# A change to a kernel

A Trainium2 kernel in Tile. Each change is traced through the code before it is run; then its result is given, and at the end why.

## The inputs

The reference program's inputs, by name, type and shape:

~~~text
L0_attn_a_x: float32 [8, 256, 128]
L0_attn_a_w_q: float32 [128, 64]
L0_attn_a_w_k: float32 [128, 64]
L0_attn_a_w_v1: float32 [128, 64]
L0_attn_a_w_v2: float32 [64, 128]
L0_attn_b_W_theta: float32 [32, 128]
L0_attn_b_W_phi: float32 [32, 128]
L0_attn_b_W_g: float32 [128, 128]
L0_ffn_router_w: float32 [8, 128]
L0_ffn_router_b: float32 [8]
L0_ffn_w1: float32 [8, 128, 512]
L0_ffn_b1: float32 [8, 512]
L0_ffn_w2: float32 [8, 512, 128]
L0_ffn_b2: float32 [8, 128]
L0_ffn_gamma: float32 [128]
L0_ffn_beta: float32 [128]
L1_attn_a_q_w: float32 [128, 128]
L1_attn_a_q_b: float32 [128]
L1_attn_a_k_w: float32 [128, 128]
L1_attn_a_k_b: float32 [128]
L1_attn_a_v_w: float32 [128, 256]
L1_attn_a_v_b: float32 [256]
L1_attn_a_g_w: float32 [128, 256]
L1_attn_a_g_b: float32 [256]
L1_attn_a_o_w: float32 [256, 128]
L1_attn_a_o_b: float32 [128]
L1_attn_b_Wq: float32 [128, 128]
L1_attn_b_Aq: float32 [128, 8]
L1_attn_b_Bq: float32 [8, 128]
L1_attn_b_Wk: float32 [128, 128]
L1_attn_b_Ak: float32 [128, 8]
L1_attn_b_Bk: float32 [8, 128]
L1_attn_b_Wv: float32 [128, 128]
L1_attn_b_Av: float32 [128, 8]
L1_attn_b_Bv: float32 [8, 128]
L1_attn_b_Wo: float32 [128, 128]
L1_attn_b_bo: float32 [128]
L1_ffn_w_gate: int32 [384, 128]
L1_ffn_w_up: int32 [384, 128]
L1_ffn_w_down: int32 [128, 384]
~~~

## The kernel

This version passes the check below.

~~~python
from contextlib import ExitStack
import numpy as np
import concourse.bass as bass
import concourse.tile as tile
from concourse import mybir
from concourse.masks import make_identity
from concourse._compat import with_exitstack
F32 = mybir.dt.float32
I32 = mybir.dt.int32
AF = mybir.ActivationFunctionType
ALU = mybir.AluOpType
AX = mybir.AxisListType
P = 128
B, S, D = 8, 256, 128
GROUPS = 4
NT = 4
N = NT * P
HEADS = 16
KDIM = 8
VDIM = 16
VONE = VDIM + 1
ONES = 16
EPS = 1e-5
MASKED = -1e30
PAIRS = [(b, h2) for b in range(2) for h2 in range(HEADS // 2)]
HEADS_NEXT = "heads"
TAIL = "tail"
@with_exitstack
def hybrid(ctx: ExitStack, tc: tile.TileContext, t: dict, out: bass.AP):
    nc = tc.nc
    const = ctx.enter_context(tc.tile_pool(name="const", bufs=1))
    work = ctx.enter_context(tc.tile_pool(name="work", bufs=2))
    work3 = ctx.enter_context(tc.tile_pool(name="work3", bufs=3))
    small = ctx.enter_context(tc.tile_pool(name="small", bufs=4))
    psum = ctx.enter_context(tc.tile_pool(name="psum", bufs=2, space=bass.MemoryType.PSUM))
    def two_banks():
        return psum.tile([P, 2, N], F32, tag="two", name="ps_two")
    def one_bank():
        return psum.tile([P, N], F32, tag="one", name="ps_one", bufs=3)
    def held_bank():
        return psum.tile([P, N], F32, tag="held", name="ps_held", bufs=1)
    def load(name, shape, src=None, dtype=F32):
        tl = const.tile(shape, dtype, tag=name, name=f"c_{name}")
        nc.sync.dma_start(tl, t[name] if src is None else src)
        return tl
    def load_row(name, n):
        tl = const.tile([P, n], F32, tag=name, name=f"c_{name}")
        nc.scalar.dma_start(tl, t[name].partition_broadcast(P))
        return tl
    x = []
    x_in = t["x"].rearrange("(g t p) d -> g p t d", p=P, t=NT)
    x_out = out.rearrange("b s d -> (b s) d").rearrange("(g t p) d -> g p t d", p=P, t=NT)
    for g in range(GROUPS):
        x.append(const.tile([P, NT, D], F32, tag=f"x{g}", name=f"x{g}"))
    nc.sync.dma_start(x[0], x_in[0])
    w_qkv1 = load("a_qkv1", [P, 3, 64])
    for g in range(1, GROUPS):
        nc.sync.dma_start(x[g], x_in[g])
    w_v2 = load("a_v2", [64, D])
    w1 = load("f_w1", [P, 512])
    w2 = load("f_w2", [P, 4, D], t["f_w2"].rearrange("(c p) d -> p c d", p=P))
    w_tpg = load("b_tpg", [P, 192])
    w_ret_qk = load("r_qk", [P, 4, P])
    rot_tab = load("r_tab", [P, 4, S])
    w_ret_vg = load("r_vg", [P, 512])
    w_ret_o = load("r_o", [P, 2, D], t["r_o"].rearrange("(c p) d -> p c d", p=P))
    wi_gate = load("g_gate", [P, 384], dtype=I32)
    wi_up = load("g_up", [P, 384], dtype=I32)
    wi_down = load("g_down", [P, 3, D], t["g_down"].rearrange("(c p) d -> p c d", p=P), dtype=I32)
    w_lora = load("l_w", [P, 3, P])
    lora_a = load("l_a", [8, 3, P])
    lora_b = load("l_b", [8, 3, P])
    w_lora_o = load("l_o", [P, D])
    b1 = const.tile([P, 4], F32, tag="f_b1", name="c_f_b1")
    nc.scalar.dma_start(b1, t["f_b1"])
    b2 = load_row("f_b2", D)
    gamma = load_row("f_gamma", D)
    beta = load_row("f_beta", D)
    b_ret_qk = const.tile([P, 4], F32, tag="r_qkb", name="c_r_qkb")
    nc.scalar.dma_start(b_ret_qk, t["r_qkb"])
    b_ret_vg = load_row("r_vgb", 512)
    b_ret_o = load_row("r_ob", D)
    b_lora_o = load_row("l_ob", D)
    ident = const.tile([P, P], F32, tag="ident", name="ident")
    make_identity(nc, ident)
    minus_half = const.tile([P, 32], F32, tag="mhalf", name="mhalf")
    nc.gpsimd.memset(minus_half, -0.5)
    causal_add = const.tile([P, 3, P], F32, tag="causal_add", name="causal_add")
    nc.gpsimd.memset(causal_add, 0.0)
    causal_mul = const.tile([P, 1, P], F32, tag="causal_mul", name="causal_mul")
    nc.gpsimd.memset(causal_mul, 1.0)
    for c in (0, 2):
        nc.gpsimd.affine_select(
            out=causal_add[:, c, :], in_=causal_add[:, c, :], compare_op=ALU.is_ge,
            fill=MASKED, base=0, pattern=[[-1, P]], channel_multiplier=1,
        )
    nc.gpsimd.affine_select(
        out=causal_mul[:, 0, :], in_=causal_mul[:, 0, :], compare_op=ALU.is_ge,
        fill=0.0, base=0, pattern=[[1, P]], channel_multiplier=-1,
    )
    chunk_mul = const.tile([P, 64], F32, tag="chunk_mul", name="chunk_mul")
    for e in range(2):
        half = slice(64 * e, 64 * e + 64)
        nc.gpsimd.tensor_copy(chunk_mul[half, :], causal_mul[half, 0, half])
    causal_add = causal_add.rearrange("p a b -> p (a b)")
    own_head = const.tile([P, HEADS, VONE], F32, tag="own_head", name="own_head")
    nc.gpsimd.memset(own_head, 1.0)
    for step, base in ((-KDIM, 0), (KDIM, KDIM - 1)):
        nc.gpsimd.affine_select(
            out=own_head, in_=own_head, compare_op=ALU.is_ge, fill=0.0, base=base,
            pattern=[[step, HEADS], [0, VONE]], channel_multiplier=1 if base == 0 else -1,
        )
    values32 = []
    for g in range(2):
        values32.append(const.tile([P, NT, HEADS, 32], F32, tag=f"v{g}", name=f"values32_{g}"))
        nc.gpsimd.memset(values32[g], 1.0)
    spreads = []
    for g in range(2):
        spreads.append(const.tile([P, 4, 2, N], F32, tag=f"spread{g}", name=f"spread{g}"))
        nc.gpsimd.memset(spreads[g][:, :, 0, :], 0.0)
        nc.gpsimd.memset(spreads[g][:, :, 1, :], 1.0)
    def dequantised(wi):
        w = wi.bitcast(F32)
        nc.vector.tensor_copy(w, wi)
        nc.vector.tensor_scalar_mul(w, w, float(np.float32(1.0 / 127.0)))
        return w
    def prepare_ffn_int():
        return (
            dequantised(wi_gate),
            dequantised(wi_up),
            dequantised(wi_down),
        )
    def prepare_lora():
        w = w_lora
        ps = one_bank()
        for i in range(3):
            nc.tensor.matmul(
                ps[:, i * P : (i + 1) * P], lora_a[:, i, :], lora_b[:, i, :], start=True, stop=True
            )
        nc.vector.scalar_tensor_tensor(
            w.rearrange("p i d -> p (i d)"), ps[:, : 3 * P], 2.0,
            w_lora.rearrange("p i d -> p (i d)"), ALU.mult, ALU.add,
        )
        nc.vector.tensor_scalar_mul(w[:, 0, :], w[:, 0, :], float(KDIM**-0.5))
        return w
    def centre_values():
        for w in (w_ret_vg, b_ret_vg):
            v = w[:, : HEADS * VDIM].rearrange("p (h d) -> p h d", h=HEADS)
            mean = const.tile([P, HEADS], F32, tag="r_mean", name="r_mean")
            nc.vector.tensor_reduce(mean, v, AX.X, ALU.add)
            nc.vector.scalar_tensor_tensor(
                v, spread_over(mean, VDIM), -1.0 / VDIM, v, ALU.mult, ALU.add
            )
    def flat(tl):
        return tl.rearrange("p a b -> p (a b)")
    def tokens(row, n):
        return row.unsqueeze(1).to_broadcast([P, n, row.shape[1]])
    def layernorm(src):
        stats = small.tile([P, NT, 6], F32, tag="ln_stats", name="ln_stats")
        mv = small.tile([P, NT, 2], F32, tag="ln_mv", name="ln_mv")
        rstd = small.tile([P, NT], F32, tag="ln_rstd", name="ln_rstd")
        y = work3.tile([P, NT, D], F32, tag="ln_y", name="ln_y")
        for i in range(NT):
            nc.vector.bn_stats(stats[:, i, :], src[:, i, :])
            nc.vector.bn_aggr(mv[:, i, :], stats[:, i, :])
        inverse_root(rstd, mv[:, :, 1], 1.0)
        yield
        for i in range(NT):
            nc.vector.tensor_scalar(
                y[:, i, :], src[:, i, :], mv[:, i, 0:1], rstd[:, i : i + 1], ALU.subtract, ALU.mult
            )
        return y
    def inverse_root(rstd, var, scale):
        nc.vector.tensor_scalar(rstd, var, scale, EPS, ALU.mult, ALU.add)
        nc.gpsimd.tensor_tensor(rstd, rstd, minus_half[:, : rstd.shape[1]], ALU.pow)
    def newton_root(r, a):
        t = small.tile(list(a.shape), F32, tag="root_t", name="root_t")
        nc.vector.tensor_scalar(
            t.bitcast(I32), a.bitcast(I32), 1, None, ALU.logical_shift_right
        )
        nc.vector.tensor_scalar(
            r.bitcast(I32), t.bitcast(I32), -1.0, float(0x5F3759DF), ALU.mult, ALU.add
        )
        for _ in range(3):
            nc.vector.tensor_tensor(t, r, r, ALU.mult)
            nc.vector.scalar_tensor_tensor(t, t, -0.5, a, ALU.mult, ALU.mult)
            nc.vector.scalar_tensor_tensor(r, t, 1.5, r, ALU.add, ALU.mult)
    def transposed(y):
        ps = one_bank()
        for i in range(NT):
            nc.tensor.transpose(ps[:, i * P : (i + 1) * P], y[:, i, :], ident)
        yT = work3.tile([P, N], F32, tag="yT", name="yT")
        nc.scalar.copy(yT, ps)
        yield
        return yT
    def normalised(g):
        y = yield from layernorm(x[g])
        return (yield from transposed(y))
    def add_row_to(g, row):
        nc.gpsimd.tensor_tensor(x[g], x[g], tokens(row, NT), ALU.add)
    def add_to(g, tiles, ps):
        xs = flat(x[g][:, tiles, :])
        nc.vector.tensor_tensor(xs, ps, xs, ALU.add)
    def causal_attention(g):
        yT = yield from normalised(g)
        qk = work.tile([64, 2, N], F32, tag="a_qk", name="a_qk")
        v1T = work.tile([64, N], F32, tag="a_v1T", name="a_v1T")
        ps = two_banks()
        for i in range(2):
            nc.tensor.matmul(ps[:64, i, :], w_qkv1[:, i, :], yT, start=True, stop=True)
        nc.vector.tensor_copy(qk, ps[:64])
        ps = one_bank()
        nc.tensor.matmul(ps[:64, :], w_qkv1[:, 2, :], yT, start=True, stop=True)
        nc.scalar.copy(v1T, ps[:64, :])
        yield
        values = work.tile([P, NT, D], F32, tag="values", name="a_values")
        ps = one_bank()
        for i in range(NT):
            nc.tensor.matmul(
                ps[:, i * P : (i + 1) * P], v1T[:, i * P : (i + 1) * P], w_v2, start=True, stop=True
            )
        nc.scalar.copy(flat(values), ps)
        yield
        for b in range(2):
            at = b * S
            blocks = ((0, 0, P), (P, P, 3 * P))
            ps = one_bank()
            for q0, lo, hi in blocks:
                nc.tensor.matmul(
                    ps[:, lo:hi], qk[:, 0, at + q0 : at + q0 + P], qk[:, 1, at : at + hi - lo],
                    start=True, stop=True,
                )
            s = work.tile([P, 3 * P], F32, tag="rows0", name="a_s")
            nc.vector.scalar_tensor_tensor(s, ps[:, : 3 * P], 0.125, causal_add, ALU.mult, ALU.add)
            nmax = small.tile([P, 2], F32, tag="a_nmax", name="a_nmax")
            sums = small.tile([P, 2], F32, tag="a_sums", name="a_sums")
            p = work.tile([P, 3 * P], F32, tag="rows1", name="a_p")
            for i, (q0, lo, hi) in enumerate(blocks):
                nc.vector.tensor_reduce(nmax[:, i : i + 1], s[:, lo:hi], AX.X, ALU.max, negate=True)
                nc.scalar.activation(
                    p[:, lo:hi], s[:, lo:hi], AF.Exp, bias=nmax[:, i : i + 1],
                    accum_out=sums[:, i : i + 1],
                )
            nc.vector.reciprocal(sums, sums)
            yield
            ps = held_bank()
            for i in range(3):
                nc.tensor.transpose(ps[:, i * P : (i + 1) * P], p[:, i * P : (i + 1) * P], ident)
            pT = work.tile([P, 3 * P], F32, tag="rows2", name="a_pT")
            nc.scalar.copy(pT, ps[:, : 3 * P])
            yield
            ps = one_bank()
            nc.tensor.matmul(ps[:, :P], pT[:, :P], values[:, 2 * b, :], start=True, stop=True)
            nc.tensor.matmul(
                ps[:, P:S], pT[:, P : 2 * P], values[:, 2 * b, :], start=True, stop=False
            )
            nc.tensor.matmul(
                ps[:, P:S], pT[:, 2 * P :], values[:, 2 * b + 1, :], start=False, stop=True
            )
            for i in range(2):
                xs = x[g][:, 2 * b + i, :]
                nc.vector.scalar_tensor_tensor(
                    xs, ps[:, i * P : (i + 1) * P], sums[:, i : i + 1], xs, ALU.mult, ALU.add
                )
    def linear_attention(g):
        yT = yield from normalised(g)
        thetaT = work.tile([32, N], F32, tag="b_thetaT", name="b_thetaT")
        ps = one_bank()
        nc.tensor.matmul(ps[:32, :], w_tpg[:, :32], yT, start=True, stop=True)
        nc.scalar.mul(thetaT, ps[:32, :], float(D**-0.5))
        pg = work.tile([P, NT, 160], F32, tag="rows3", name="b_pg")
        ps = two_banks()
        for i in range(NT):
            nc.tensor.matmul(
                ps[:, i // 2, (i % 2) * 160 : (i % 2) * 160 + 160], yT[:, i * P : (i + 1) * P],
                w_tpg[:, 32:], start=True, stop=True,
            )
        nc.vector.tensor_copy(pg.rearrange("p (a b) f -> p a (b f)", a=2), ps[:, :, :320])
        yield
        m = work.tile([32, 2, D], F32, tag="b_m", name="b_m")
        ps = one_bank()
        for b in range(2):
            for i in range(2):
                nc.tensor.matmul(
                    ps[:32, b * D : (b + 1) * D], pg[:, 2 * b + i, :32], pg[:, 2 * b + i, 32:],
                    start=(i == 0), stop=(i == 1),
                )
        nc.scalar.copy(flat(m), ps[:32, : 2 * D])
        yield
        ps = one_bank()
        for i in range(NT):
            nc.tensor.matmul(
                ps[:, i * D : (i + 1) * D], thetaT[:, i * P : (i + 1) * P], m[:, i // 2, :],
                start=True, stop=True,
            )
        add_to(g, slice(0, NT), ps)
    def ffn_relu(g):
        y = yield from layernorm(x[g])
        yT = yield from transposed(y)
        hT = work.tile([P, 4, N], F32, tag="hT", name="f_hT")
        for c2 in range(2):
            ps = two_banks()
            for k in range(2):
                c = 2 * c2 + k
                nc.tensor.matmul(ps[:, k, :], w1[:, c * P : (c + 1) * P], yT, start=True, stop=True)
            nc.scalar.activation(
                hT[:, 2 * c2, :], ps[:, 0, :], AF.Relu, bias=b1[:, 2 * c2 : 2 * c2 + 1]
            )
            nc.vector.tensor_scalar(
                hT[:, 2 * c2 + 1, :], ps[:, 1, :], b1[:, 2 * c2 + 1 : 2 * c2 + 2], 0.0,
                ALU.add, ALU.max,
            )
        nc.gpsimd.tensor_tensor(y, y, tokens(b2, NT), ALU.add)
        add_row_to(g, beta)
        yield
        ps = one_bank()
        for i in range(NT):
            for c in range(4):
                nc.tensor.matmul(
                    ps[:, i * D : (i + 1) * D], hT[:, c, i * P : (i + 1) * P], w2[:, c, :],
                    start=(c == 0), stop=(c == 3),
                )
        z = work.tile([P, NT, D], F32, tag="rows3", name="f_z")
        nc.vector.tensor_tensor(flat(z), ps, flat(y), ALU.add)
        yield
        zn = yield from layernorm(z)
        nc.gpsimd.tensor_tensor(zn, zn, tokens(gamma, NT), ALU.mult)
        nc.vector.tensor_tensor(flat(x[g]), flat(x[g]), flat(zn), ALU.add)
    def spread_heads(qk, g):
        spread = spreads[g % 2]
        for h in range(HEADS):
            i, j = h % 4, h // 4
            nc.sync.dma_start(
                spread[32 * i : 32 * i + KDIM, j, :, :], qk[KDIM * h : KDIM * (h + 1), :, :]
            )
        return spread
    def by_query(o):
        oT = work.tile([P, 2 * S], F32, tag="rows0", name="h_oT")
        nc.vector.tensor_copy(oT, o)
        ps = one_bank()
        for m in range(2):
            for j in range(2):
                nc.tensor.transpose(
                    ps[:, (2 * m + j) * P : (2 * m + j + 1) * P],
                    oT[:, j * S + m * P : j * S + (m + 1) * P], ident,
                )
        return ps.rearrange("p (h c) -> p h c", c=32)
    def of_heads(y, half):
        return y.rearrange("p (m h) d -> p m h d", m=2)[:, :, 8 * half : 8 * half + 8, :]
    def spread_over(a, n):
        return a.unsqueeze(2).to_broadcast([P, a.shape[1], n])
    def retention(g):
        yT = yield from normalised(g)
        add_row_to(g, b_ret_o)
        qk = work.tile([P, 2, N], F32, tag="qk", name="qk")
        for i in range(2):
            ps = two_banks()
            part = []
            for k in range(2):
                n = 2 * i + k
                nc.tensor.matmul(ps[:, k, :], w_ret_qk[:, n, :], yT, start=True, stop=True)
                r = work.tile([P, N], F32, tag=f"rows{k}", name=f"r_rot{k}")
                nc.vector.scalar_tensor_tensor(
                    r.rearrange("p (b s) -> p b s", b=2),
                    ps[:, k, :].rearrange("p (b s) -> p b s", b=2), b_ret_qk[:, n : n + 1],
                    tokens(rot_tab[:, n, :], 2), ALU.add, ALU.mult,
                )
                part.append(r)
            nc.gpsimd.tensor_tensor(qk[:, i, :], part[0], part[1], ALU.add)
        heads = spread_heads(qk, g)
        v = values32[g % 2]
        gate = work.tile([P, NT, 256], F32, tag="r_gate", name="r_gate")
        for i in range(NT):
            ps = one_bank()
            nc.tensor.matmul(ps, yT[:, i * P : (i + 1) * P], w_ret_vg, start=True, stop=True)
            nc.vector.tensor_tensor(
                v[:, i, :, :VDIM], ps[:, :256].rearrange("p (h d) -> p h d", h=HEADS),
                b_ret_vg[:, :256].rearrange("p (h d) -> p h d", h=HEADS), ALU.add,
            )
            nc.vector.tensor_tensor(gate[:, i, :], ps[:, 256:], b_ret_vg[:, 256:], ALU.add)
        nc.scalar.activation(flat(gate), flat(gate), AF.Silu)
        yield HEADS_NEXT
        def scores(b):
            s = work.tile([P, 4, 8, 64], F32, tag="hT", name="r_s")
            for i2 in range(2):
                ps = two_banks()
                for jt in range(8):
                    for e in range(2):
                        for k in range(2):
                            rows = slice(32 * (2 * i2 + k), 32 * (2 * i2 + k) + KDIM)
                            at = b * S + (jt % 2) * P + 64 * e
                            nc.tensor.matmul(
                                ps[64 * e : 64 * e + 64, k, 64 * jt : 64 * jt + 64],
                                heads[rows, jt // 2, 1, at : at + 64],
                                heads[rows, jt // 2, 0, at : at + 64], start=True, stop=True,
                            )
                nc.vector.tensor_tensor(
                    s[:, 2 * i2 : 2 * i2 + 2, :, :].rearrange("p i n q -> p (i n) q"),
                    ps.rearrange("p k (n q) -> p (k n) q", q=64), tokens(chunk_mul, 16), ALU.mult,
                )
            return s
        def states(b):
            ps = one_bank()
            for m in range(2):
                at = b * S + m * P
                nc.tensor.transpose(ps[:, m * P : (m + 1) * P], qk[:, 1, at : at + P], ident)
            k = work.tile([P, 2, P], F32, tag="l_y", name="r_k")
            nc.scalar.copy(flat(k), ps[:, : 2 * P])
            yield
            state = work.tile([P, 3, HEADS, VONE], F32, tag="r_state", name="r_state")
            for n, pieces in enumerate((((0, 64),), ((0, P),), ((0, P), (1, 64)))):
                ps = one_bank()
                for c, (m, rows) in enumerate(pieces):
                    nc.tensor.matmul(
                        ps[:, : HEADS * VONE], k[:rows, m, :], v[:rows, 2 * b + m, :, :VONE],
                        start=(c == 0), stop=(c == len(pieces) - 1),
                    )
                nc.vector.tensor_tensor(
                    state[:, n, :, :], ps[:, : HEADS * VONE].rearrange("p (h d) -> p h d", h=HEADS),
                    own_head, ALU.mult,
                )
            return state
        def weighted(b, s, state):
            o = work3.tile([P, 4, HEADS, VONE], F32, tag="probs", name="r_o", bufs=4)
            o, sq = o[:, :2, :, :], o[:, 2:, :, :]
            for m in range(2):
                ps = held_bank()
                for e in range(2):
                    if m + e > 0:
                        at = b * S + m * P + 64 * e
                        nc.tensor.matmul(
                            ps[64 * e : 64 * e + 64, : HEADS * VONE], qk[:, 0, at : at + 64],
                            state[:, 2 * m + e - 1, :, :], start=True, stop=False,
                        )
                for h in range(HEADS):
                    for e in range(2):
                        half = slice(64 * e, 64 * e + 64)
                        alone = m + e == 0
                        nc.tensor.matmul(
                            ps[half, VONE * h : VONE * (h + 1)], s[half, h % 4, h // 4 * 2 + m, :],
                            v[half, 2 * b + m, h, :VONE], start=alone,
                            stop=alone or h == HEADS - 1,
                        )
                of = ps[:, : HEADS * VONE]
                nc.scalar.copy(o[:, m, :, :].rearrange("p h d -> p (h d)"), of)
                nc.scalar.activation(
                    sq[:, m, :, :].rearrange("p h d -> p (h d)"), of, AF.Square
                )
            return o, sq
        def finished(b, o, sq):
            o, sq = (a.rearrange("p m h d -> p (m h) d") for a in (o, sq))
            stat = small.tile([P, 3, 2 * HEADS], F32, tag="r_stat", name="r_stat")
            den, var, root = (stat[:, n, :] for n in range(3))
            nc.vector.tensor_scalar(
                den, sq[:, :, VDIM], 1.0, float(VDIM * EPS), ALU.max, ALU.mult
            )
            nc.vector.tensor_reduce(var, sq[:, :, :VDIM], AX.X, ALU.add)
            nc.vector.tensor_tensor(var, var, den, ALU.add)
            newton_root(root, var)
            y = work.tile([P, 2 * HEADS, VDIM], F32, tag="rows2", name="r_y")
            nc.vector.scalar_tensor_tensor(
                y, o[:, :, :VDIM], float(VDIM**0.5), spread_over(root, VDIM), ALU.mult, ALU.mult
            )
            nc.gpsimd.tensor_tensor(flat(y), flat(y), flat(gate[:, 2 * b : 2 * b + 2, :]), ALU.mult)
            yield
            ps = one_bank()
            yf = flat(y)
            for c in range(2):
                for m in range(2):
                    nc.tensor.transpose(
                        ps[:, c * S + m * P : c * S + (m + 1) * P],
                        yf[:, m * 256 + c * P : m * 256 + (c + 1) * P], ident,
                    )
            oT = work.tile([P, 2, S], F32, tag="oT", name="r_oT")
            nc.scalar.copy(flat(oT), ps)
            yield
            ps = one_bank()
            for m in range(2):
                for c in range(2):
                    nc.tensor.matmul(
                        ps[:, m * D : (m + 1) * D], oT[:, c, m * P : (m + 1) * P], w_ret_o[:, c, :],
                        start=(c == 0), stop=(c == 1),
                    )
            add_to(g, slice(2 * b, 2 * b + 2), ps[:, : 2 * D])
        def sequence(b):
            s = scores(b)
            yield
            state = yield from states(b)
            yield
            o, sq = weighted(b, s, state)
            yield
            yield from finished(b, o, sq)
        first, second = sequence(0), sequence(1)
        next(first)
        yield
        next(first)
        going = [first, second]
        while going:
            yield
            going = [part for part in going if next(part, going) is not going]
    def ffn_silu(g, w_gate, w_up, w_down):
        yT = yield from normalised(g)
        hT = work.tile([P, 3, N], F32, tag="hT", name="g_hT")
        for c in range(3):
            ps = two_banks()
            cols = slice(c * P, (c + 1) * P)
            nc.tensor.matmul(ps[:, 0, :], w_gate[:, cols], yT, start=True, stop=True)
            nc.tensor.matmul(ps[:, 1, :], w_up[:, cols], yT, start=True, stop=True)
            nc.scalar.activation(hT[:, c, :], ps[:, 0, :], AF.Silu)
            nc.vector.tensor_tensor(hT[:, c, :], ps[:, 1, :], hT[:, c, :], ALU.mult)
            if c > 0:
                yield
        ps = one_bank()
        for i in range(NT):
            for c in range(3):
                nc.tensor.matmul(
                    ps[:, i * D : (i + 1) * D], hT[:, c, i * P : (i + 1) * P], w_down[:, c, :],
                    start=(c == 0), stop=(c == 2),
                )
        add_to(g, slice(0, NT), ps)
    def softmax_attention(g, w):
        yT = yield from normalised(g)
        add_row_to(g, b_lora_o)
        qk = work.tile([P, 2, N], F32, tag="qk", name="qk")
        ps = two_banks()
        for i in range(2):
            nc.tensor.matmul(ps[:, i, :], w[:, i, :], yT, start=True, stop=True)
        nc.scalar.copy(flat(qk), flat(ps))
        qk = spread_heads(qk, g)
        v = values32[g % 2]
        ps = one_bank()
        for i in range(NT):
            nc.tensor.matmul(
                ps[:, i * D : (i + 1) * D], yT[:, i * P : (i + 1) * P], w[:, 2, :],
                start=True, stop=True,
            )
        nc.scalar.copy(
            v[:, :, :, :KDIM].rearrange("p t h d -> p (t h) d"),
            ps.rearrange("p (n d) -> p n d", d=KDIM),
        )
        yield HEADS_NEXT
        def place(h):
            return slice(32 * (h % 4), 32 * (h % 4) + KDIM), h // 4
        def scores(b, h2):
            ps = two_banks()
            for m in range(2):
                for k in range(2):
                    rows, j = place(2 * h2 + k)
                    nc.tensor.matmul(
                        ps[:, k, m * S : (m + 1) * S],
                        qk[rows, j, 0, b * S + m * P : b * S + (m + 1) * P],
                        qk[rows, j, 1, b * S : (b + 1) * S], start=True, stop=True,
                    )
                yield
            h = 2 * h2 % 8
            nc.vector.tensor_reduce(
                nmax[b, h2 // 4][:, :, h : h + 2].rearrange("p m h -> p h m"),
                ps.rearrange("p k (m s) -> p k m s", m=2), AX.X, ALU.max, negate=True,
            )
        def beside_queries(b, half):
            ps = one_bank()
            nc.tensor.transpose(ps[:16, :P], flat(nmax.pop((b, half))), ident)
            rows = small.tile([16, P], F32, tag="l_rows", name="l_rows")
            nc.vector.tensor_copy(rows, ps[:16, :P])
            for m in range(2):
                for j in range(2):
                    nc.sync.dma_start(
                        qk[KDIM : P : 32, 2 * half + j, 0, b * S + m * P : b * S + (m + 1) * P],
                        rows[8 * m + 4 * j : 8 * m + 4 * j + 4, :],
                    )
        def weights(b, h2):
            ps = [one_bank() for _ in range(2)]
            for c in range(2):
                for k in range(2):
                    rows, j = place(2 * h2 + k)
                    rows = slice(rows.start, rows.start + 32)
                    nc.tensor.matmul(
                        ps[k][:, c * S : (c + 1) * S],
                        qk[rows, j, 1, b * S + c * P : b * S + (c + 1) * P],
                        qk[rows, j, 0, b * S : (b + 1) * S], start=True, stop=True,
                    )
                yield
            p = work3.tile([P, 2, N], F32, tag="probs", name="l_p", bufs=4)
            for k in range(2):
                nc.scalar.activation(p[:, k, :], ps[k], AF.Exp)
            return p
        def weighted(b, pairs, o):
            for c in range(2):
                for k in range(2):
                    for h2, p in pairs:
                        h = 2 * h2 + k
                        i, j = h % 4, h // 4
                        nc.tensor.matmul(
                            o[32 * i : 32 * (i + 1), (j % 2) * S : (j % 2 + 1) * S],
                            v[:, 2 * b + c, h, :], p[:, k, c * S : (c + 1) * S],
                            start=(c == 0), stop=(c == 1),
                        )
        def divided(o, y, half):
            ps = by_query(o)
            rsum = small.tile([P, 16], F32, tag="l_rsum", name="l_rsum")
            nc.vector.reciprocal(rsum, ps[:, :, ONES])
            nc.vector.tensor_tensor(
                of_heads(y, half), ps[:, :, :KDIM].rearrange("p (m h) d -> p m h d", m=2),
                spread_over(rsum, KDIM).rearrange("p (m h) d -> p m h d", m=2), ALU.mult,
            )
        def finished(b, y):
            ps = one_bank()
            yf = flat(y)
            for m in range(2):
                nc.tensor.transpose(ps[:, m * P : (m + 1) * P], yf[:, m * D : (m + 1) * D], ident)
            oT = work.tile([P, S], F32, tag="oT", name="l_oT")
            nc.scalar.copy(oT, ps[:, :S])
            yield
            ps = one_bank()
            for m in range(2):
                nc.tensor.matmul(
                    ps[:, m * D : (m + 1) * D], oT[:, m * P : (m + 1) * P], w_lora_o,
                    start=True, stop=True,
                )
            add_to(g, slice(2 * b, 2 * b + 2), ps[:, : 2 * D])
        LAG = 6
        nmax, made, ends = {}, [], []
        for n in range(len(PAIRS) + LAG + 2):
            first, second = None, None
            if n < len(PAIRS):
                b, h2 = PAIRS[n]
                if h2 % 4 == 0:
                    nmax[b, h2 // 4] = small.tile([P, 2, 8], F32, tag="l_nmax", name="l_nmax")
                first = scores(b, h2)
            if 0 <= n - LAG < len(PAIRS):
                second = weights(*PAIRS[(n - LAG) ^ 1])
            p = None
            for _ in range(3):
                for steps in (first, second):
                    try:
                        if steps is not None:
                            next(steps)
                    except StopIteration as stop:
                        p = stop.value if steps is second else p
            if n < len(PAIRS) and h2 % 4 == 3:
                beside_queries(b, h2 // 4)
            if len(made) == 2:
                b, h2 = PAIRS[n - LAG - 2]
                if h2 == 0:
                    y = work.tile([P, 2 * HEADS, KDIM], F32, tag="l_y", name="l_y")
                if h2 % 4 == 0:
                    o = held_bank()
                weighted(b, made, o)
                if h2 % 4 == 2:
                    divided(o, y, h2 // 4)
                if h2 == 6:
                    ends.append(finished(b, y))
                made = []
            if p is not None:
                made.append((PAIRS[(n - LAG) ^ 1][1], p))
            for end in ends:
                next(end, None)
            yield TAIL if n >= len(PAIRS) - 1 else None
        yield from ends[-1]
    def last(g, *w):
        yield from ffn_silu(g, *w)
        nc.sync.dma_start(x_out[g], x[g])
    def parts():
        for layer in (causal_attention, ffn_relu, linear_attention, ffn_relu):
            for g in range(GROUPS):
                yield g, layer(g)
        w_ffn = prepare_ffn_int()
        w_eff = prepare_lora()
        centre_values()
        for g in range(GROUPS):
            yield g, retention(g)
        for g in range(GROUPS):
            yield g, ffn_silu(g, *w_ffn)
        for g in range(GROUPS):
            yield g, softmax_attention(g, w_eff)
        for g in range(GROUPS):
            yield g, last(g, *w_ffn)
    todo = parts()
    upcoming = next(todo, None)
    active = {}
    while upcoming or active:
        while upcoming and len(active) < 2 and upcoming[0] not in active:
            active[upcoming[0]] = (upcoming[1], None)
            upcoming = next(todo, None)
        for g, (part, said) in list(active.items()):
            oldest = next(iter(active))
            if said == HEADS_NEXT and g != oldest and active[oldest][1] != TAIL:
                continue
            try:
                active[g] = (part, next(part))
            except StopIteration:
                del active[g]
def _retention_tables():
    idx = np.arange(S, dtype=np.float32)
    half = (1.0 / np.power(10000.0, np.linspace(0.0, 1.0, KDIM // 2))).astype(np.float32)
    angle = (idx[None, :] * np.repeat(half, 2)[:, None]).astype(np.float64)
    sign = np.where(np.arange(KDIM) % 2 == 0, -1.0, 1.0)[:, None]
    cos, sin = np.cos(angle), np.sin(angle) * sign
    m = np.arange(S, dtype=np.float64)
    tab = np.empty((HEADS, KDIM, 4, S))
    for h in range(HEADS):
        log_decay = np.log1p(-(2.0 ** (-5.0 - h)))
        norm = np.sqrt(np.cumsum(np.exp(m * log_decay)))
        of_q = np.exp(m * log_decay) / norm
        of_k = np.exp(-m * log_decay) * KDIM**-0.5
        for n, (f, r) in enumerate(((of_q, cos), (of_q, sin), (of_k, cos), (of_k, sin))):
            tab[h, :, n, :] = f[None, :] * r
    return tab.reshape(P, 4, S).astype(np.float32)
def _layout(i):
    def swapped(a):
        return a.reshape(*a.shape[:-1], -1, 2)[..., ::-1].reshape(a.shape)
    q, qb, k, kb = (i[f"L1_attn_a_{n}"] for n in ("q_w", "q_b", "k_w", "k_b"))
    lora = "qkv"
    return {
        "x": i["L0_attn_a_x"].reshape(B * S, D),
        "a_qkv1": np.stack([i[f"L0_attn_a_{n}"] for n in ("w_q", "w_k", "w_v1")], 1),
        "a_v2": i["L0_attn_a_w_v2"],
        "f_w1": i["L0_ffn_w1"][0],
        "f_w2": i["L0_ffn_w2"][0],
        "f_b1": i["L0_ffn_b1"][0].reshape(4, P).T,
        "f_b2": i["L0_ffn_b2"][0],
        "f_gamma": i["L0_ffn_gamma"],
        "f_beta": i["L0_ffn_beta"],
        "b_tpg": np.concatenate([i[f"L0_attn_b_W_{n}"] for n in ("theta", "phi", "g")], 0).T,
        "r_qk": np.stack([q, swapped(q), k, swapped(k)], 1),
        "r_qkb": np.stack([qb, swapped(qb), kb, swapped(kb)], 1),
        "r_tab": _retention_tables(),
        "r_vg": np.concatenate([i["L1_attn_a_v_w"], i["L1_attn_a_g_w"]], 1),
        "r_vgb": np.concatenate([i["L1_attn_a_v_b"], i["L1_attn_a_g_b"]]),
        "r_o": i["L1_attn_a_o_w"],
        "r_ob": i["L1_attn_a_o_b"],
        "g_gate": i["L1_ffn_w_gate"].T,
        "g_up": i["L1_ffn_w_up"].T,
        "g_down": i["L1_ffn_w_down"].T,
        "l_w": np.stack([i[f"L1_attn_b_W{n}"].T for n in lora], 1),
        "l_a": np.stack([i[f"L1_attn_b_A{n}"].T for n in lora], 1),
        "l_b": np.stack([i[f"L1_attn_b_B{n}"] for n in lora], 1),
        "l_o": i["L1_attn_b_Wo"].T,
        "l_ob": i["L1_attn_b_bo"],
    }
def kernel(**inputs):
    import concourse.bacc as bacc
    from concourse.bass_utils import run_bass_kernel_spmd
    nc = bacc.Bacc("TRN2", target_bir_lowering=False, num_devices=1)
    arrays, t = {}, {}
    for name, a in _layout({k: np.asarray(v) for k, v in inputs.items()}).items():
        a = np.ascontiguousarray(a)
        arrays[f"in_{name}"] = a
        t[name] = nc.dram_tensor(
            f"in_{name}", a.shape, mybir.dt.from_np(a.dtype), kind="ExternalInput"
        ).ap()
    out = nc.dram_tensor("out", (B, S, D), F32, kind="ExternalOutput").ap()
    with tile.TileContext(nc) as tc:
        hybrid(tc, t, out)
    return run_bass_kernel_spmd(nc, [arrays], core_ids=[0]).results[0]["out"]
~~~

## The check

Each version is built for the chip and then run in the instruction-level simulator with its race detector on. The run must end, and the outputs must be finite and agree with the reference within bounds. A version can fail by a data race, a semaphore race, a deadlock, NaN or inf, wrong values, a read of memory that it has not written, or a refusal by the build. The simulator fills memory that was never written with NaN and refuses most reads of bytes that still belong to an earlier tile. Tile gives a tile its slot at its first write; tiles of one tag take their slots in the order in which the code first writes them, while other ready work may be reordered; a deadlock over slots is found when the kernel is built. The race detector takes semaphore waits and drains, with what follows from them, as order. Queue order serves between TensorE's matmuls and transposes, except in the row-tile case below; on another engine it does not order a compute instruction's write after an earlier compute instruction's read, whatever the distance. It also counts as data races, when nothing orders them, two engines on one PSUM bank and 32-partition quadrant, reads included; two matmuls from different row tiles of one tiling mode into one bank and quadrant; and two Pool instructions in which different Q7 cores both read or both write the same 16 partitions, the cores being counted from each operand's start partition. A wait on an engine's compute instruction covers its earlier compute instructions. Most reads of SBUF or PSUM bytes last written under another tensor's name are refused, padding included.

## Change 1, to the kernel above

~~~diff
--- before.py
+++ after.py
@@ -23,7 +23,6 @@
 EPS = 1e-5
 MASKED = -1e30
 PAIRS = [(b, h2) for b in range(2) for h2 in range(HEADS // 2)]
-HEADS_NEXT = "heads"
 TAIL = "tail"
 @with_exitstack
 def hybrid(ctx: ExitStack, tc: tile.TileContext, t: dict, out: bass.AP):
@@ -203,8 +202,8 @@
         nc.vector.tensor_tensor(xs, ps, xs, ALU.add)
     def causal_attention(g):
         yT = yield from normalised(g)
-        qk = work.tile([64, 2, N], F32, tag="a_qk", name="a_qk")
-        v1T = work.tile([64, N], F32, tag="a_v1T", name="a_v1T")
+        qk = work.tile([64, 2, N], F32, tag="qk", name="a_qk")
+        v1T = work.tile([64, N], F32, tag="b_thetaT", name="a_v1T")
         ps = two_banks()
         for i in range(2):
             nc.tensor.matmul(ps[:64, i, :], w_qkv1[:, i, :], yT, start=True, stop=True)
@@ -297,7 +296,7 @@
     def ffn_relu(g):
         y = yield from layernorm(x[g])
         yT = yield from transposed(y)
-        hT = work.tile([P, 4, N], F32, tag="hT", name="f_hT")
+        hT = work.tile([P, 4, N], F32, tag="hT", bufs=3, name="f_hT")
         for c2 in range(2):
             ps = two_banks()
             for k in range(2):
@@ -326,8 +325,7 @@
         zn = yield from layernorm(z)
         nc.gpsimd.tensor_tensor(zn, zn, tokens(gamma, NT), ALU.mult)
         nc.vector.tensor_tensor(flat(x[g]), flat(x[g]), flat(zn), ALU.add)
-    def spread_heads(qk, g):
-        spread = spreads[g % 2]
+    def spread_heads(qk, spread):
         for h in range(HEADS):
             i, j = h % 4, h // 4
             nc.sync.dma_start(
@@ -367,9 +365,9 @@
                 )
                 part.append(r)
             nc.gpsimd.tensor_tensor(qk[:, i, :], part[0], part[1], ALU.add)
-        heads = spread_heads(qk, g)
-        v = values32[g % 2]
-        gate = work.tile([P, NT, 256], F32, tag="r_gate", name="r_gate")
+        heads = spread_heads(qk, spreads[0])
+        v = values32[0]
+        gate = work.tile([P, NT, 256], F32, tag="r_gate", bufs=1, name="r_gate")
         for i in range(NT):
             ps = one_bank()
             nc.tensor.matmul(ps, yT[:, i * P : (i + 1) * P], w_ret_vg, start=True, stop=True)
@@ -379,9 +377,9 @@
             )
             nc.vector.tensor_tensor(gate[:, i, :], ps[:, 256:], b_ret_vg[:, 256:], ALU.add)
         nc.scalar.activation(flat(gate), flat(gate), AF.Silu)
-        yield HEADS_NEXT
+        yield
         def scores(b):
-            s = work.tile([P, 4, 8, 64], F32, tag="hT", name="r_s")
+            s = work.tile([P, 4, 8, 64], F32, tag="hT", bufs=3, name="r_s")
             for i2 in range(2):
                 ps = two_banks()
                 for jt in range(8):
@@ -496,11 +494,11 @@
         next(first)
         going = [first, second]
         while going:
-            yield
+            yield TAIL if len(going) == 1 else None
             going = [part for part in going if next(part, going) is not going]
     def ffn_silu(g, w_gate, w_up, w_down):
         yT = yield from normalised(g)
-        hT = work.tile([P, 3, N], F32, tag="hT", name="g_hT")
+        hT = work.tile([P, 3, N], F32, tag="hT", bufs=3, name="g_hT")
         for c in range(3):
             ps = two_banks()
             cols = slice(c * P, (c + 1) * P)
@@ -526,8 +524,8 @@
         for i in range(2):
             nc.tensor.matmul(ps[:, i, :], w[:, i, :], yT, start=True, stop=True)
         nc.scalar.copy(flat(qk), flat(ps))
-        qk = spread_heads(qk, g)
-        v = values32[g % 2]
+        qk = spread_heads(qk, spreads[1])
+        v = values32[1]
         ps = one_bank()
         for i in range(NT):
             nc.tensor.matmul(
@@ -538,7 +536,7 @@
             v[:, :, :, :KDIM].rearrange("p t h d -> p (t h) d"),
             ps.rearrange("p (n d) -> p n d", d=KDIM),
         )
-        yield HEADS_NEXT
+        yield
         def place(h):
             return slice(32 * (h % 4), 32 * (h % 4) + KDIM), h // 4
         def scores(b, h2):
@@ -660,36 +658,47 @@
     def last(g, *w):
         yield from ffn_silu(g, *w)
         nc.sync.dma_start(x_out[g], x[g])
-    def parts():
-        for layer in (causal_attention, ffn_relu, linear_attention, ffn_relu):
-            for g in range(GROUPS):
-                yield g, layer(g)
-        w_ffn = prepare_ffn_int()
-        w_eff = prepare_lora()
-        centre_values()
-        for g in range(GROUPS):
-            yield g, retention(g)
-        for g in range(GROUPS):
-            yield g, ffn_silu(g, *w_ffn)
-        for g in range(GROUPS):
-            yield g, softmax_attention(g, w_eff)
-        for g in range(GROUPS):
-            yield g, last(g, *w_ffn)
-    todo = parts()
-    upcoming = next(todo, None)
-    active = {}
-    while upcoming or active:
-        while upcoming and len(active) < 2 and upcoming[0] not in active:
-            active[upcoming[0]] = (upcoming[1], None)
-            upcoming = next(todo, None)
-        for g, (part, said) in list(active.items()):
-            oldest = next(iter(active))
-            if said == HEADS_NEXT and g != oldest and active[oldest][1] != TAIL:
+    made = {}
+    def prepare(g):
+        if g == 0:
+            centre_values()
+            made["ffn"] = prepare_ffn_int()
+            made["lora"] = prepare_lora()
+        yield from linear_attention(g)
+    layers = (
+        (causal_attention, 8.0, 12),
+        (ffn_relu, 8.0, 5),
+        (prepare, 4.0, 5),
+        (ffn_relu, 8.0, 5),
+        (retention, 20.0, 14),
+        (lambda g: ffn_silu(g, *made["ffn"]), 9.0, 5),
+        (lambda g: softmax_attention(g, made["lora"]), 28.0, 28),
+        (lambda g: last(g, *made["ffn"]), 9.0, 5),
+    )
+    LAG = 14.0
+    at = [LAG * g for g in range(GROUPS)]
+    where = [-1] * GROUPS
+    steps, said = [None] * GROUPS, [None] * GROUPS
+    while any(n < len(layers) for n in where):
+        for g in sorted(range(GROUPS), key=lambda g: at[g]):
+            if where[g] == len(layers):
                 continue
+            if steps[g] is None:
+                n = where[g] + 1
+                among_heads = n in (4, 6)
+                if n == len(layers):
+                    where[g] = n
+                    continue
+                if among_heads and any(where[o] == n and said[o] != TAIL for o in range(g)):
+                    at[g] = max(at[g], max(at[o] for o in range(g) if where[o] == n)) + 0.1
+                    continue
+                where[g], steps[g], said[g] = n, layers[n][0](g), None
             try:
-                active[g] = (part, next(part))
+                said[g] = next(steps[g])
             except StopIteration:
-                del active[g]
+                steps[g], said[g] = None, TAIL
+            at[g] += layers[where[g]][1] / layers[where[g]][2]
+            break
 def _retention_tables():
     idx = np.arange(S, dtype=np.float32)
     half = (1.0 / np.power(10000.0, np.linspace(0.0, 1.0, KDIM // 2))).astype(np.float32)
~~~

### Trace

1. The diff, hunk by hunk.
 - `HEADS_NEXT` goes.
 - `a_qk` moves to tag "qk" and `a_v1T` to "b_thetaT", both in `work` (2 slots).
 - All "hT" tiles get `bufs=3`.
 - `spread_heads` takes the spread tile as an argument.
 - Retention always uses `spreads[0]` and `values32[0]`; `r_gate` gets `bufs=1`.
 - Retention yields `TAIL` once one sequence is left.
 - Softmax attention always uses `spreads[1]` and `values32[1]`.
 - The two-group driver becomes a timed driver over four groups, with lag 14, a cost per step, and a start gate for layers 4 and 6.

2. Space. "hT" grows by one 8 KiB slot. `a_qk` (2 × 4 KiB) and `a_v1T` (2 × 2 KiB) lose their own tags, and `r_gate` loses 4 KiB. `qk` is [P, 2, N], the same 4 KiB per partition as `a_qk`; the thetaT tile is 2 KiB like `a_v1T`. The net change is a reduction, so space closes.

3. Names. The outer `made`, `LAG`, `at` and `steps` meet inner names. Softmax assigns its own `made`, `LAG` and `steps`; every inner `at` is assigned locally. `made["ffn"]` and `made["lora"]` are read inside lambdas at layers 5 to 7, after `prepare(0)` has filled them at layer 2. `centre_values()` also runs there, before any retention. Closed.

4. Step counts, in calls of `next` up to and including StopIteration:
 - causal: 2 + 2 + 4 yields, 9 calls × 0.667 = 6.0
 - ffn_relu: 6 × 1.6 = 9.6
 - prepare: 5 × 0.8 = 4.0
 - retention: 12 × 1.4286 = 17.14
 - ffn_silu: 5 × 1.8 = 9.0
 - softmax: 28 × 1.0

 Group 0 starts retention at 29.2, ffn_silu at 46.34 and softmax at 55.34. Group g is 14·g later if no gate delays it.

5. Is `r_gate` with one slot, and the single `spreads[0]`, safe under retention's new `TAIL`? Each sequence has seven steps: scores, two for states, weighted, three for finished. Call 5 runs the first sequence's step 2; call 5+i runs loop trip i, so the first is removed in call 10, when the second has done its step 5. `TAIL` follows. By then `heads` (step 1), `v` (steps 3 and 4) and `gate` (step 5) have had their last reads in both sequences. Group 1 arrives at 43.2; group 0 is then at 29.2 + 14.29 = 43.49, having made call 10, so the gate opens with no delay. Closed, and the lag stays 14.

6. Can a higher group overtake a lower one, since the gate looks only at `range(g)`? Costs are equal for all groups and the retention gate adds nothing, so groups reach retention in order. Closed for layer 4.

7. Tag "qk" with causal tiles in it: group 2's `a_qk` begins near 29.3 and group 0's retention `qk` near 32; group 3's `a_qk` near 43.3 comes after group 0's last read of `qk` (call 9, 40.6). No third tile needs a reader that depends on it. For "hT", near 37.2 four tiles are wanted: two `r_s`, group 1's and group 2's `f_hT`. The fourth waits for the first `r_s`, whose reader `weighted` (37.8) needs the held bank and "probs", not the waiting `f_hT`. No cycle there.

8. Held bank and "probs" are now shared by retention and softmax at the same time. Could `r_o` precede a `p` that the held `o` still needs? Group 0's `o` spans n=8 to 10 (66.34 to 68.34), then 12 to 14, 16 to 18, and 20 to 22 (78.34 to 80.34). Group 2's `weighted` falls at 65.77 and 68.63, outside those spans. Group 3's falls at 79.77, inside the last span, but the final `p` is made at n=21 (79.34), ahead of `r_o`. The closing `weighted(b, made, o)` needs nothing later in the "probs" order, so no cycle. Group 3's second is at 82.63, while group 1's first `o` comes near 84.4. Closed.

9. Does softmax's `TAIL` guard the now single `spreads[1]`? Its line is `yield TAIL if n >= len(PAIRS) - 1 else None`, so `TAIL` first comes at n=15. Calls 1 to 3 end at the bare `yield` after the values; call 4 is n=0, so n=15 is call 19. At n=15 only `scores` has finished its pairs. `second = weights(*PAIRS[(n - LAG) ^ 1])` with inner LAG 6 runs until n=21, and `weighted` until n=22.

10. When does group 1 write? It arrives at 55.34 + 14 and is blocked, being bumped to 0.1 past group 0 each time. With group 0 at offset 18, group 1 sits at 18.1. Group 0 makes call 19, says `TAIL`, and stands at 19. Group 1 starts:
 - offset 18.1: group 1 call 1 (layernorm)
 - 19: group 0 call 20 (n=16)
 - 19.1: group 1 call 2 (transpose)
 - 20: group 0 call 21 (n=17)
 - 20.1: group 1 call 3

 Call 3 runs `qk = spread_heads(qk, spreads[1])`, then `nc.scalar.copy(v[:, :, :, :KDIM]...` with `v = values32[1]`.

11. Which reads of group 0 follow in code order? At n=18 to 21, `weights` takes PAIRS[13], [12], [15], [14] and reads both `qk[rows, j, 1, ...]` and `qk[rows, j, 0, ...]` from `spreads[1]`: batch 1, heads 8 to 15. These tiles hold group 1's q and k now. At n=18 `weighted` takes pairs 10 and 11, and later pairs 12 to 15, with `v[:, 2 * b + c, h, :]`, also group 1's. So the affected heads of batch 1 in group 0 use another group's values.

12. Does anything preserve the old contents? `spreads` and `values32` are single const tiles, not rotated slots. Tile orders accesses as the code traces them: the overwrite waits for earlier reads, and later reads wait for the overwrite. That gives no race, only the wrong data in a clean order. In the earlier version `spreads[g % 2]` gave the two active groups separate copies, which made `TAIL` at n=15 sufficient. Now both groups name the same one. Groups 2 and 3 are gated by the same early `TAIL`.

13. Could it surface as NaN or inf first? The row of negated maxima for batch 1 of group 0 remains until group 1's own `beside_queries`, while scores come from group 1's q and k. The exponent is no longer bounded by zero, but overflow would need a difference near 88, which nothing printed suggests. All bytes read were written under the same tile names.

14. Forecast: the build finds no slot cycle in the places traced, and retention's single copy is guarded. Softmax's single copy is released six iterations too early, on every schedule, because the trace order itself is wrong. Group 0, batch 1 gets group 1's q, k and v in half or more of its heads, and these are added into `x`. Finite but wrong outputs are expected; a slot deadlock missed among the four overlapping groups is the lesser possibility.

Verdict before the run: it gives wrong values (chance of passing: 5 in 100).

### Result

The version produced NaN or inf.

~~~text
NonfiniteError: dt.float32@ps_one_3433_set:[[512, 128], [1, 512]]_acted has 253 nonfinite elements, 0.38604736328125%
~~~

## Trying a fix

Steps 9 to 12 found it: the early softmax `TAIL`. Step 13 misjudged only the symptom: the 253 nonfinite elements, 0.386 percent of the [128, 512] `ps_one` under `AF.Exp` in `weights`, fit mixed scores and maxima overflowing. `TAIL` must follow the last `weighted`, at n=22.

~~~diff
--- before.py
+++ after.py
@@ -654,5 +654,5 @@
             for end in ends:
                 next(end, None)
-            yield TAIL if n >= len(PAIRS) - 1 else None
+            yield TAIL if n >= len(PAIRS) + LAG else None
         yield from ends[-1]
     def last(g, *w):
~~~

With the inner `LAG` of 6, `TAIL` comes at n=22, after the last `weights` at 21 and the closing `weighted`, so the next group overwrites `spreads[1]` and `values32[1]` only after every read. No space is added. Group 1 starts at 80.44 instead of 73.44, and waiting groups tie in index order. Its first `p`, near 89.4, follows group 3's retention, ending at 88.34. A slot cycle or hidden race in the new order remains the smaller risk. Chance of passing: 88 in 100.

The patched version passed the check.

The pass confirms that softmax's `TAIL` at n=22 puts the refill behind the group's last reads, which cures the fault without another copy; the patched version was not run on a chip. It gives up overlap at the softmax handovers, including the next group's layernorm and transposes, which touch neither shared tile. Retention's release stayed as changed. The pass does not show which group overflowed, and the message names a `ps_one` but no function, so `AF.Exp` in `weights` is inferred from the code.

## Why change 1 failed

The rule comes from the code: a single tile may be refilled only after the last traced reader of its old contents. Tile enforces the wrong traced order faithfully, so a chip would also compute with another group's data.

The trace in hindsight. Steps 9 to 12 found the cause; step 13 chose the wrong symptom. It said overflow "would need a difference near 88, which nothing printed suggests". That treated missing input ranges as evidence of small scores. Step 14 carried this into its forecast of finite outputs. Its "six iterations too early" fits only the reads of q and k, which end at n=21; `values32[1]` is read until n=22, seven iterations after the first `TAIL`.

The printed code shows the guard disappearing: the maxima from `nmax` belong to one group and the product to another, so a group's own maximum no longer bounds the exponent. Heads 8 to 15 give 8 × 256 × 256 = 524,288 such exponentials per handover. There are three handovers, and a nonfinite value on the way already fails the check. Input magnitudes are not printed, so NaN or inf was the stronger forecast and not a certainty.

Step 11's ranges stand, with more detail: `weights` goes wrong for heads 8 to 15, but `weighted` reads foreign `v` for pairs 10 to 15, heads 4 to 15. Step 5's early release in retention holds on a recount, and the patched version passes with it unchanged. The trace named no second fault.

To carry over. When per-group copies become one shared tile, find the last traced reader before accepting an early-release signal. If one overwritten operand of an `Exp` is bounded by a stored maximum from the old data, treat overflow as a likely first symptom.
